# A change to a kernel

A Trainium2 kernel in raw Bass. Each change is traced through the code before it is run; then its result is given, and at the end why.

## The inputs

From the reference program:

~~~python
kernel_name = 'mk_early_fusion_d1_tok_img768_r4_aaea8b'
~~~

The reference program's inputs, by name, type and shape:

~~~text
x: float32 [8, 3, 96, 96]
txt: float32 [8, 128, 192]
L0_tok_proj_w: float32 [192, 768]
L0_tok_proj_b: float32 [192]
L0_tok_pos_embed: float32 [1, 36, 192]
L0_attn_e: float32 [2, 512, 192]
L0_attn_p: float32 [2, 512, 192]
L0_attn_ln_w: float32 [192]
L0_attn_W_qk: float32 [12, 192]
L0_attn_W_o: float32 [192, 2304]
L0_attn_wte: float32 [50257, 192]
L0_ffn_ln_w: float32 [192]
L0_ffn_w_router: float32 [192, 16]
L0_ffn_wi: float32 [16, 192, 768]
L0_ffn_wo: float32 [16, 768, 192]
~~~

## The kernel

This version passes the check below. Parts that the changes do not touch are left out, as marked.

~~~python
import numpy as np
import concourse.bass as bass
from concourse import mybir
from contextlib import ExitStack
NBATCH, SEQ, EMB, HEADS = 8, 164, 192, 12
IMG = 36
EF = 2 * IMG
SA = 128
SB = SEQ - SA
EC = 96
E0, E1 = 128, EMB - 128
HB = 3
# ... lines 13 to 16 left out
SLOTS = NBATCH + NBT
# ... lines 18 to 21 left out
NSLOT = 4
VOCAB = 50257
WR = 14
# ... lines 25 to 47 left out
GROUPS = [(0, 8), (8, 9), (9, 10), (10, 11)]
STAGE = [(0, 9), (9, SLOTS)]
def program(nc, patches, projw, projb, pos, txtA, txtB, txtBp, wqk, lnw, lnc, wte, wo_attn,
# ... lines 51 to 57 left out
    with ctx:
# ... lines 59 to 62 left out
        def sem(name):
            return ctx.enter_context(nc.semaphore(name))
# ... lines 65 to 70 left out
        H = sb("H", [128, SLOTS, EMB])
        hB = sb("hB", [SB, NBATCH, EMB])
# ... lines 73 to 76 left out
        wr_sb = sb("wr_sb", [EC, 2, EXP])
        rstd = sb("rstd", [128, 2, NBATCH])
        nmr = sb("nmr", [128, 2, NBATCH])
# ... lines 80 to 82 left out
        zT = sb("zT", [EC, 2, SEQ])
        w2 = sb("w2", [EC, 2, HEADS])
        Awf = sb("AwA", [128, 2 * HEADS * SA])
        AwA, AwB = Awf[0:EC, :].rearrange("p (k h s) -> p k h s", k=2, h=HEADS), sb("AwB", [EC, 2, HEADS, SB])
        PA, PB = sb("PA", [128, HEADS, SA]), sb("PB", [HB * SB, NG, SEQ])
        PTA = [sb(f"PTA{x}", [128, HEADS, SA], f32r) for x in "HL"]
        PTB0, PTB1 = ([sb(f"PTB{i}{x}", [128, HEADS, SB], f32r) for x in "HL"] for i in range(2))
        negmax, lsum, rn = sb("negmax", [128, 16]), sb("lsum", [128, 16]), sb("rn", [128, 16])
        rinv = sb("rinv", [128, 16])
        oTA, oTB = sb("oTA", [128, WCH, SA]), sb("oTB", [128, WCH, NBATCH * SB])
        wbuf = sb("wbuf", [128, WBUF * WR * EMB])
        wchunk = [wbuf[:, i * WR * EMB:(i + 1) * WR * EMB] for i in range(WBUF)]
        WIN, WON = 2 * FC * 128, FC * EMB
        wx = [sb(f"wx{q}", [128, WIN + WON]) for q in range(NSLOT)]
        wi_sb = [w[0:EC, 0:WIN].rearrange("p (k c m) -> p k c m", k=2, c=FC) for w in wx]
        wo_x = [w[:, WIN:WIN + WON].rearrange("p (c e) -> p c e", c=FC) for w in wx]
        wtail = sb("wtail", [WTAIL, EMB])
        plain = wx[0][:, :]
        psums = wx[1][:, 0:WPLAIN * EMB]
# ... lines 102 to 111 stand in the diff
        nT = wbuf[0:EC, 0:2 * SLOTS * 128].rearrange("p (k n) -> p k n", k=2)
        pay = sb("pay", [128, SLOTS, DW])
        payf = pay[:, :, :].rearrange("p j w -> p (j w)")
        mat32 = payf[:, 0:NMAT * 128]
        norm, base = pay[:, :, D_X:D_X + EMB], pay[:, :, D_BASE:D_BASE + EMB]
        drow = H[:, :, :]
        xb = [Awf[0:T, q * DW:(q + 1) * DW] for q in range(XBUF)]
        ysb = [paf[0:T, p * EMB:(p + 1) * EMB] for p in range(2)]
        yrow = [sb(f"yrow{p}", [T, 1], i32) for p in range(2)]
        xT = paf[0:EC, 2 * EMB:2 * EMB + 2 * T].rearrange("p (k n) -> p k n", k=2)
        hT = Awf[:, XBUF * DW:XBUF * DW + FC * T].rearrange("p (c n) -> p c n", c=FC)
        fst = sb("fst", [128, SLOTS, 6])
        fmv = sb("fmv", [128, SLOTS, 2])
        var = sb("var", [128, 2, SLOTS])
        rsq, nwt = sb("rsq", [128, 2, SLOTS]), sb("nwt", [128, 2, SLOTS])
# ... lines 127 to 142 left out
        ln96, one = sb("ln96", [EC, 2]), sb("one", [128, 1])
# ... lines 144 to 146 left out
        bS = [pb("bS0"), pb("bS1")]
        bT = [pb("bT0"), pb("bT1")]
        bO = [pb("bO0"), pb("bO1")]
        bE = pb("bE")
        bJ = pb("bJ")
        cst_in, cst2_in, mat_in, pat_in, txt_in, hb_in, pos_in, w_in, late_in, wo_in = (sem(n) for n in
            ("cst_in", "cst2_in", "mat_in", "pat_in", "txt_in", "hb_in", "pos_in", "w_in", "late_in", "wo_in"))
        wte_in = [sem(f"wte_in{i}") for i in range(WBUF)]
        wte_first = sem("wte_first")
        plain_in, plain_used = sem("plain_in"), sem("plain_used")
# ... lines 157 to 163 stand in the diff
        t_ready, t_used = sem("t_ready"), sem("t_used")
        o_ready, o_used, e_ready, e_used = (sem(n) for n in ("o_ready", "o_used", "e_ready", "e_used"))
        j_ready, j_used, jb_ready = sem("j_ready"), sem("j_used"), sem("jb_ready")
        acc_ready, avg_sum, avg_ready, c_ready, c_used = (sem(n) for n in ("acc_ready", "avg_sum", "avg_ready", "c_ready", "c_used"))
        tl_used, vl_ready, vz_ready = (sem(n) for n in ("tl_used", "vl_ready", "vz_ready"))
        rinv_ready, w2_ready = sem("rinv_ready"), sem("w2_ready")
        var_ready, pow_ready, basepar_ready, base_ready = (sem(n) for n in ("var_ready", "pow_ready", "basepar_ready", "base_ready"))
        norm_ready, nT_sum, nT_ready, lg_ready, le_ready, lx_ready = (sem(n) for n in
            ("norm_ready", "nT_sum", "nT_ready", "lg_ready", "le_ready", "lx_ready"))
        oh_ready, rank_ready, kp_ready, grank_ready, pos_ready, tab_ready = (sem(n) for n in
            ("oh_ready", "rank_ready", "kp_ready", "grank_ready", "pos_ready", "tab_ready"))
        jb_used, hc_ready = sem("jb_used"), sem("hc_ready")
        be_ready, be_row = sem("be_ready"), sem("be_row")
        ohz_ready, zero_ready, zero_done, scattered = sem("ohz_ready"), sem("zero_ready"), sem("zero_done"), sem("scattered")
        wi_in, wox_in = ([sem(f"{n}{p}") for p in range(NSLOT)] for n in ("wi_in", "wox_in"))
        x_in = [sem(f"x_in{q}") for q in range(XBUF)]
        xT_sum, xT_ready = sem("xT_sum"), sem("xT_ready")
        h0_sum, h1_sum, h0_ready, h1_ready, y_sum, y_ready = (sem(n) for n in
            ("h0_sum", "h1_sum", "h0_ready", "h1_ready", "y_sum", "y_ready"))
        y_out = [sem(f"y_out{p}") for p in range(2)]
        drop_ready, drop_out, pool_seq, ones_ready = (sem(n) for n in ("drop_ready", "drop_out", "pool_seq", "ones_ready"))
        even_stored, odd_stored = sem("even_stored"), sem("odd_stored")
        def is0(b):
            return isinstance(b, int) and b == 0
# ... lines 188 to 204 left out
        def pt_round(q, x, bank):
            if q < 3:
                return PTA[x][:, 4 * q:4 * q + 4, :], bank[:, 0:4 * SA].rearrange("p (h s) -> p h s", h=4)
            if q == 3:
                return PTB0[x][:, :, :], bank[:, 0:HEADS * SB].rearrange("p (h s) -> p h s", h=HEADS)
            return PTB1[x][0:SB, :, :], bank[0:SB, 0:HEADS * SB].rearrange("p (h s) -> p h s", h=HEADS)
        def o_round(b, g):
            if g < 3:
                return oTA[:, 4 * g:4 * g + 4, :], bO[g % 2][:, 0:4 * SA].rearrange("p (h s) -> p h s", h=4)
            return oTB[:, 0:HEADS, ds(b * SB, SB)], bO[1][:, 0:HEADS * SB].rearrange("p (h s) -> p h s", h=HEADS)
        def e_round(b, g):
            if g < 3:
                return oTA[:, HEADS + 2 * g:HEADS + 2 * g + 2, :], bE[:, 0:2 * SA].rearrange("p (h s) -> p h s", h=2)
            return oTB[:, HEADS:WCH, ds(b * SB, SB)], bE[:, 0:6 * SB].rearrange("p (h s) -> p h s", h=6)
# ... lines 219 to 223 left out
        BANK = (1, 0, 0, 1, 0)
# ... lines 225 to 229 left out
        def _(sp):
            def plain_loads(sp):
                for n in range(WPLAIN):
                    if n:
                        sp.wait_ge(plain_used, 4 * n)
# ... lines 235 to 245 stand in the diff
            sp.dma_start(H[0:BP, NBATCH:SLOTS, :], txtBp).then_inc(late_in, 16)
            sp.dma_start(cst2[:], cst2_d[:, 0:C_MAT]).then_inc(cst2_in, 16)
            sp.dma_start(wtail[:], wte[VOCAB - WTAIL:VOCAB, :]).then_inc(wtail_in, 16)
            sp.dma_start(mat32, cst2_d[:, C_MAT:NCST2]).then_inc(mat_in, 16)
            plain_loads(sp)
            for w in wte_in:
                sp.wait_ge(w, 16 * ((WCHUNKS - WPLAIN) // WBUF - 1))
            sp.wait_ge(zero_ready, 1)
            for n in range(XROWS // (ZB * T)):
                sp.dma_start(xd[n * ZB * T:(n + 1) * ZB * T, :].rearrange("(p n) e -> p n e", n=ZB),
                             zeros[0:T, :].unsqueeze(1).to_broadcast([T, ZB, DW])).then_inc(zero_done, 16)
            def weights(e, q):
                sp.dma_start(wi_sb[q], wi[ds(e, 1)].rearrange("x p k c m -> (x p) k c m")).then_inc(wi_in[q], 16)
                sp.dma_start(wo_x[q], wo[ds(e, 1)].rearrange("x p c e -> (x p) c e")).then_inc(wox_in[q], 16)
            for q in range(2, NSLOT):
                weights(q, q)
            sp.wait_ge(acc_ready, 1)
            for q in range(2):
                weights(q, q)
            sp.wait_ge(scattered, 16 * SLOTS)
            for q in range(XBUF - 1):
                rows(sp, q, q)
            nb = count_blocks(sp)
            def block_loads(i, q, extra):
                b = i * XBUF + q
                if extra:
                    with sp.If(b + NSLOT < nb):
                        e = sp.value_load(beI[0:1, ds(b + NSLOT - EXP, 1)], min_val=0, max_val=EXP - 1)
                        sp.wait_ge(y_sum, b + 1)
                        weights(e, q)
                else:
                    sp.wait_ge(y_sum, b + 1)
# ... lines 278 to 285 left out
            with sp.If(EXP < nb):
                block_loads(EXP // XBUF - 1, XBUF - 1, True)
                with sp.Fori(EXP // XBUF, (MAXB + XBUF - 1) // XBUF) as i:
                    for q in range(XBUF):
                        with sp.If(i * XBUF + q + 1 < nb):
                            block_loads(i, q, True)
            sp.wait_ge(y_out[0], (nb + 1) // 2 * 16)
            sp.sem_inc(even_stored, 1)
            sp.wait_ge(y_out[1], nb // 2 * 16)
            sp.sem_inc(odd_stored, 1)
            sp.wait_ge(drop_out, 16 * SLOTS)
        @block.gpsimd
        def _(pool):
# ... lines 299 to 309 left out
            nc.gpsimd.memset(zeros[:], 0.0).then_inc(pool_step, 1)
            pool.wait_ge(pool_step, 2)
            nc.gpsimd.memset(zeros[:, D_ROW:D_ROW + 1], float(BIG)).then_inc(zero_ready, 1)
            def rsqrt(y, x, k):
# ... lines 314 to 320 stand in the diff
                    hs, ss, dst = (slice(4 * g, 4 * g + 4), slice(0, SA), AwA) if g < 3 else (slice(0, HEADS), slice(SA, SEQ), AwB)
                    for k in ks:
                        o = dst[:, k, hs, :]
                        nc.gpsimd.tensor_tensor(o, zT[:, k, ss].unsqueeze(1).to_broadcast(list(o.shape)),
                                                w2[:, k, hs].unsqueeze(2).to_broadcast(list(o.shape)),
                                                ALU.mult).then_inc(aw_ready, 1)
            def add_wte(c, s, before):
                if is0(before):
# ... lines 329 to 332 left out
                pool.dma_start(wchunk[s], wv[:, ds(c, 1), :].rearrange("p c x -> p (c x)"), accum_op=ALU.add,
                               max_dma_last_dim=WR * EMB * 4 // 2).then_inc(wte_in[s], 16)
            def add_wte_nth(i, r):
                add_wte(6 * i + r + WBUF, r % 2, 3 * i + r // 2)
            def normalise(b, rounds=range(SPR)):
                for r in rounds:
                    pool.wait_ge(rn_ready, SPR * b + r + 1)
                    if r < 3:
                        t, q = PA[:, 4 * r:4 * r + 4, :], rn[:, 4 * r:4 * r + 4]
                    else:
                        q0 = 2 * (r - 3)
# ... lines 344 to 357 stand in the diff
                    if r is not None and k < 3:
                        add_wte_nth(i, r + k)
                    if k == 0:
                        weigh(b + 1, t_before(b, "z") + 1, (0, 1), (0, 1))
                    elif k == 1:
                        weigh(b + 1, t_before(b, "z") + 1, (0, 1), (2,))
# ... lines 364 to 366 left out
                    elif k == 2:
                        normalise(b + 1, (1,))
                        weigh(b + 1, t_before(b, "z") + 1, (0, 1), (3,))
# ... lines 370 to 373 left out
            def add_mean():
                pool.wait_ge(c_used, 1)
                pool.wait_ge(j_used, NBATCH - 2)
                nc.gpsimd.tensor_tensor(H[:, 0:NBATCH, :], H[:, 0:NBATCH, :], cN[:, :].unsqueeze(1).to_broadcast([128, NBATCH, EMB]),
# ... lines 378 to 384 stand in the diff
            iteration(NBATCH - 2, 0, None)
            normalise(LAST, range(3, SPR))
            for g in range(1, len(GROUPS)):
                ffn_rsqrt(g)
# ... lines 389 to 397 left out
            for B, (k0, k1) in enumerate(STAGE):
                pool.wait_ge(pos_ready, B + 1)
                pool.wait_ge(base_ready, k1)
                for j in range(k0, k1):
# ... lines 402 to 408 left out
                pool.wait_ge(y_ready, i * XBUF + q + 1)
                pool.sem_inc(pool_seq, 1)
                to_out(ysb[q % 2], yrow[q % 2][:, 0:1], y_out[q % 2])
            for_blocks(pool, nb, block_step)
# ... lines 413 to 419 stand in the diff
                act.dma_start(dst, src).then_inc(w_in, 16)
            for dst, src in ((lncol[:], lnc), (flnb[:], flnw), (wr_sb[:], wrt)):
                act.dma_start(dst, src).then_inc(late_in, 16)
            act.wait_ge(cst_in, 16)
# ... lines 424 to 435 stand in the diff
                                     ACT.Copy).then_inc(t_used, 1)
            def values(b):
                act.wait_ge(z_ready, 2 * (b + 1))
                if not is0(b):
                    act.wait_ge(e_ready, 4 * b)
                for v, z, n in ((vA, zA, 128), (vB, zB, SB)):
                    nc.scalar.activation(v[0][0:n, 0:E0], z[0:n, 0:E0], ACT.Copy)
                    nc.scalar.activation(v[0][0:n, E0 + E1:E0 + 2 * E1], z[0:n, E0:EMB], ACT.Copy).then_inc(v_ready, 1)
            def exps(b, rounds):
                for r in rounds:
                    act.wait_ge(max_ready, SPR * b + r + 1)
                    bank = bS[r % 2]
                    if r < 3:
                        for j in range(4):
                            h = 4 * r + j
                            last = nc.scalar.activation(PA[:, h, :], bank[:, j * SA:(j + 1) * SA], ACT.Exp,
                                                        bias=negmax[:, h:h + 1], accum_out=lsum[:, h:h + 1])
                    else:
                        for j in range(2):
                            q = 2 * (r - 3) + j
                            last = nc.scalar.activation(PB[:, q, :], bank[0:HB * SB, j * SEQ:(j + 1) * SEQ], ACT.Exp,
                                                        bias=negmax[0:HB * SB, 12 + q:13 + q],
                                                        accum_out=lsum[0:HB * SB, 12 + q:13 + q])
                    last.then_inc(exp_ready, 1)
            def t_copy(b, q):
                act.wait_ge(t_ready, t_before(b, q) + 1)
                dst, src = pt_round(q, 0, bT[BANK[q]])
                nc.scalar.activation(dst, src, ACT.Copy).then_inc(t_used, 1)
            def o_copy(b, g):
                act.wait_ge(o_ready, 4 * b + g + 1)
                dst, src = o_round(b, g)
                nc.scalar.activation(dst, src, ACT.Copy, scale=lncol[:, 0:1]).then_inc(o_used, 1)
# ... lines 468 to 488 left out
            act.wait_ge(w2_ready, 1)
            act.wait_ge(t_used, 1)
            for h in range(HEADS):
# ... lines 492 to 497 stand in the diff
            act.wait_ge(late_in, 16 * 4)
            iteration(0)
            iteration(1)
            act.wait_ge(mat_in, 16)
            nc.scalar.activation(mat[:, :, :].rearrange("p m s -> p (m s)"), mat32, ACT.Copy).then_inc(mat_ready, 1)
            with act.Fori(2, LAST) as b:
                iteration(b)
            def bases(g):
                act.wait_ge(basepar_ready, g + 1)
                for k in range(*GROUPS[g]):
                    nc.scalar.activation(base[:, k, :], H[:, ORD[k], :], ACT.Identity, bias=nmb[:, k:k + 1],
                                         scale=rsq1[:, k:k + 1]).then_inc(base_ready, 1)
            def nt_copy(done, k, j0, bank):
                act.wait_ge(nT_sum, done)
                nc.scalar.activation(nT[:, k, j0 * 128:(j0 + 4) * 128], bank[0:EC, 0:512], ACT.Copy).then_inc(nT_ready, 1)
            def nt_slot(done, j, bank):
                act.wait_ge(nT_sum, done)
                nc.scalar.activation(nT[:, :, j * 128:(j + 1) * 128], bank[0:EC, 0:256].rearrange("p (k n) -> p k n", k=2),
                                     ACT.Copy).then_inc(nT_ready, 1)
            def lx_exp(B):
                k0, k1 = STAGE[B]
                act.wait_ge(le_ready, B + 1)
                nc.scalar.activation(lx[:, k0:k1, :], lg[:, k0:k1, :], ACT.Exp).then_inc(lx_ready, 1)
# ... lines 521 to 544 left out
            def hidden(b):
                act.wait_ge(h0_sum, b + 1)
                nc.scalar.activation(hT[:, 0:4, :], bO[0][:, 0:4 * T].rearrange("p (c n) -> p c n", c=4), ACT.Relu).then_inc(h0_ready, 1)
# ... lines 548 to 572 left out
        def _(dve):
            chain = [0]
            def link(ins):
                chain[0] += 1
                ins.then_inc(dve_step, 1)
                dve.wait_ge(dve_step, chain[0])
            def newton(x, y, t):
                link(nc.vector.tensor_tensor(t, y, y, ALU.mult))
                link(nc.vector.tensor_tensor(t, t, x, ALU.mult))
                link(nc.vector.tensor_scalar(t, t, -0.5, 1.5, ALU.mult, ALU.add))
                link(nc.vector.tensor_tensor(y, y, t, ALU.mult))
            nc.vector.memset(ones[:], 1.0).then_inc(ones_ready, 1)
            nc.vector.memset(one[:], 1.0)
            nc.vector.memset(oneX[:], 1.0)
            nc.vector.memset(H[BP:128, NBATCH:SLOTS, :], 0.0).then_inc(ohz_ready, 1)
            link(nc.vector.memset(mv[:, :, :, :].rearrange("p a b c -> p (a b c)"), 1.0))
# ... lines 589 to 611 stand in the diff
                link(last)
                for b in range(b0, b1):
                    last = nc.vector.bn_aggr(mv[:, 0, b, :], st6[:, 0, b, :])
                link(last)
                nc.vector.tensor_scalar(nmr[:, :, b0:b1], mv[:, :, b0:b1, 1], 1.0 + eps, eps * eps, ALU.mult, ALU.add).then_inc(var_ready, 1)
            def factors(b0, b1, k):
                x, y, t = nmr[:, :, b0:b1], rstd[:, :, b0:b1], nwz[:, :, b0:b1]
                dve.wait_ge(pow_ready, k)
# ... lines 620 to 629 stand in the diff
                nc.vector.tensor_scalar(zB[0:SB, :], hB[:, ds(b, 1), :].rearrange("p b e -> p (b e)"), rstd[0:SB, 1, ds(b, 1)],
                                        nmr[0:SB, 1, ds(b, 1)], ALU.mult, ALU.add).then_inc(z_ready, 1)
            def row_max(b, r):
                dve.wait_ge(score_ready, SPR * b + r + 1)
                if r < 3:
                    nc.vector.tensor_reduce(negmax[:, 4 * r:4 * r + 4], bS[r % 2][:, :].rearrange("p (h s) -> p h s", h=4),
                                            X, ALU.max, negate=True).then_inc(max_ready, 1)
                else:
                    q = 12 + 2 * (r - 3)
                    nc.vector.tensor_reduce(negmax[0:HB * SB, q:q + 2], bS[r % 2][0:HB * SB, 0:2 * SEQ].rearrange("p (h s) -> p h s", h=2),
                                            X, ALU.max, negate=True).then_inc(max_ready, 1)
            def row_factor(b, r):
                dve.wait_ge(exp_ready, SPR * b + r + 1)
                n, q0, q1, c = (128, 4 * r, 4 * r + 4, C_NA) if r < 3 else (HB * SB, 6 + 2 * r, 8 + 2 * r, C_NB)
# ... lines 644 to 646 left out
            def t_low(b, q):
                dve.wait_ge(t_used, t_before(b, q) + 1)
                dst, src = pt_round(q, 1, bT[BANK[q]])
                nc.vector.tensor_tensor(dst, src, pt_round(q, 0, bT[0])[0], ALU.subtract).then_inc(tl_used, 1)
# ... lines 651 to 654 left out
            def value_low(b):
                dve.wait_ge(v_ready, 2 * (b + 1))
                for v, z, n in ((vA, zA, 128), (vB, zB, SB)):
# ... lines 658 to 661 left out
            def plain_sum(b, k):
                dve.wait_ge(plain_in, 16 * (b + 1))
                q = slice(k * EMB // 4, (k + 1) * EMB // 4)
                nc.vector.tensor_reduce(psums.rearrange("p (n e) -> p n e", e=EMB)[:, ds(b, 1), q].rearrange("p n e -> p (n e)"),
                                        plain.rearrange("p (r e) -> p e r", e=EMB)[:, q, :], X, ALU.add).then_inc(plain_used, 1)
            def wo_sum(i):
                c = ds(i * WSC, WSC)
                nc.vector.tensor_reduce(ws[:, 0, c], wo_sb[:, 0:HEADS, c].rearrange("p h e -> p e h"), X, ALU.add)
                nc.vector.tensor_reduce(ws[:, 1, c], wo_sb[:, HEADS:WCH, c].rearrange("p h e -> p e h"), X, ALU.add).then_inc(ws_ready, 1)
            def plain_total():
                dve.wait_ge(plain_used, 4 * WPLAIN)
                dve.wait_ge(wtail_in, 16)
                link(nc.vector.tensor_reduce(wsum[:, :], psums.rearrange("p (n e) -> p e n", e=EMB), X, ALU.add))
                link(nc.vector.tensor_tensor(wsum[0:WTAIL, :], wsum[0:WTAIL, :], wtail[:, :], ALU.add))
            def slot_total(s):
                dve.wait_ge(wte_in[s], 16 * ((WCHUNKS - WPLAIN) // WBUF - 1))
                for k in range(2):
                    q = slice(k * EMB // 2, (k + 1) * EMB // 2)
                    last = nc.vector.tensor_reduce(wfold[:, q], wchunk[s].rearrange("p (r e) -> p e r", e=EMB)[:, q, :], X, ALU.add)
                link(last)
                last = nc.vector.tensor_tensor(wsum[:, :], wsum[:, :], wfold[:, :], ALU.add)
# ... lines 683 to 686 left out
            def residual_b(i):
                dve.wait_ge(jb_ready, i + 1)
                j = NBATCH + i
                nc.vector.tensor_tensor(H[0:BP, j, :], JBANK[i][0:BP, 0:EMB], H[0:BP, j, :], ALU.add).then_inc(jb_used, 1)
                dve.wait_ge(jb_used, i + 1)
            def residual(b):
                dve.wait_ge(j_ready, b + 1)
                row = H[:, ds(b, 1), :].rearrange("p b e -> p (b e)")
# ... lines 695 to 703 stand in the diff
                                    w2[:, 0, :].unsqueeze(2).to_broadcast([EC, HEADS, SB]), ALU.mult).then_inc(awB0_ready, 1)
# ... lines 705 to 716 stand in the diff
                row_max(b, 4)
                row_factor(b, 3)
                row_factor(b, 4)
            def iteration(b):
                t_low(b, 0)
                t_low(b, 1)
                b_rows(b)
                e_copy(b, 0)
                t_low(b, 2)
                e_copy(b, 1)
# ... lines 727 to 732 stand in the diff
                t_low(b, 4)
                row_max(b + 1, 1)
                plain_sum(b, 2)
                e_copy(b, 3)
# ... lines 737 to 743 left out
                if not is0(b):
# ... lines 745 to 750 left out
            def mean():
                dve.wait_ge(avg_sum, 1)
                nc.vector.tensor_scalar(avg[:, :], bJ[:, 0:2], 1.0 / VOCAB, None, ALU.mult).then_inc(avg_ready, 1)
            def mean_rows():
                dve.wait_ge(c_ready, 1)
                link(nc.vector.tensor_copy(cS[:, :], bJ[:, 0:EMB]))
                nc.vector.tensor_scalar(cN[:, :], bJ[:, 0:EMB], cst[:, C_NA:C_NA + 1], -1.0, ALU.mult, ALU.mult).then_inc(c_used, 1)
                for i in range(NBT):
                    last = nc.vector.scalar_tensor_tensor(H[:, NBATCH + i, :], cS[:, :], cst[:, C_NBP + i:C_NBP + i + 1],
                                                          H[:, NBATCH + i, :], ALU.mult, ALU.add)
                link(last)
            def row_stats(k0, k1):
                for k in range(k0, k1):
                    last = nc.vector.bn_stats(fst[:, k, :], H[:, ORD[k], :])
                link(last)
            def variance(g):
                k0, k1 = GROUPS[g]
                for k in range(k0, k1):
                    last = nc.vector.bn_aggr(fmv[:, k, :], fst[:, k, :])
                link(last)
                v = fmv[:, k0:k1, 1]
                link(nc.vector.tensor_scalar(var[:, 0, k0:k1], v, 1e-5, None, ALU.add))
# ... lines 773 to 779 stand in the diff
                    last = nc.vector.tensor_scalar(norm[:, k, :], H[:, ORD[k], :], fmv[:, k, 0:1], rsq[:, 1, k:k + 1],
                                                   ALU.subtract, ALU.mult)
                link(last)
            def weighted(g):
                k0, k1 = GROUPS[g]
                nc.vector.tensor_tensor(norm[:, k0:k1, :], norm[:, k0:k1, :],
                                        flnb[:, :].unsqueeze(1).to_broadcast([128, k1 - k0, EMB]), ALU.mult).then_inc(norm_ready, 1)
                link(nc.vector.tensor_scalar(rsq1[:, k0:k1], rsq[:, 0, k0:k1], 1.0, None, ALU.add))
                nc.vector.scalar_tensor_tensor(nmb[:, k0:k1], fmv[:, k0:k1, 0], -1.0, rsq[:, 0, k0:k1], ALU.mult,
# ... lines 789 to 795 left out
            def routed(B):
                (k0, k1), s = STAGE[B], STAGE[B][1] - STAGE[B][0]
                bc = [128, s, EXP]
                dve.wait_ge(lg_ready, B + 1)
                logits = bS[1][:, k0 * EXP:k1 * EXP].rearrange("p (j x) -> p j x", j=s)
                em = cst2[:, C_EM:C_EM + EXP].unsqueeze(1).to_broadcast(bc)
                l, t = part(lg, B), part(l1, B)
                link(nc.vector.tensor_reduce(part(lmax, B), logits, X, ALU.max))
                nc.vector.tensor_tensor(l, logits, part(lmax, B).unsqueeze(2).to_broadcast(bc), ALU.subtract).then_inc(le_ready, 1)
# ... lines 805 to 807 left out
                textB = [k for k in KB if k0 <= k < k1]
                link(nc.vector.memset(lidx[BP:128, textB[0]:textB[-1] + 1], float(BIG)))
                nc.vector.tensor_tensor(part(oh, B), em, part(lidx, B).unsqueeze(2).to_broadcast(bc), ALU.is_equal).then_inc(oh_ready, 1)
# ... lines 811 to 822 left out
            def place(B):
# ... lines 824 to 837 left out
                if B:
                    link(nc.vector.tensor_tensor(bex[:, :], cum[:, :, :].rearrange("p t x -> p (t x)"),
                                                 cst2[:, C_BI:C_BI + 1].to_broadcast([128, 2 * EXP]), ALU.is_le))
                    nc.vector.tensor_reduce(beC[:, :], bex[:, :], X, ALU.add).then_inc(be_ready, 1)
# ... lines 842 to 856 left out
                nc.vector.tensor_tensor(part(posI, B), part(drop, B), part(posF, B), ALU.add).then_inc(pos_ready, 1)
# ... lines 858 to 936 left out
            nc.vector.tensor_scalar(nbI[:, 0:1], cum[0:1, 1, EXP - 1:EXP], 1.0 / T, EXP + 0.25, ALU.mult, ALU.add).then_inc(tab_ready, 1)
            dve.wait_ge(base_ready, SLOTS)
            for j in range(SLOTS):
                n = 128 if ORD[j] < NBATCH else BP
                nc.vector.scalar_tensor_tensor(drow[0:n, ORD[j], :], norm[0:n, j, :], pay[0:n, j, D_RP:D_RP + 1], base[0:n, j, :], ALU.mult, ALU.add)
            link(nc.vector.scalar_tensor_tensor(dropF[:, :], kept[:, :], float(BIG), pay[:, :, D_ROW], ALU.mult, ALU.add))
            nc.vector.tensor_copy(dropI[:, :], dropF[:, :]).then_inc(drop_ready, 1)
            def xt_copy(b):
                dve.wait_ge(xT_sum, b + 1)
                nc.vector.tensor_copy(xT, bT[1][0:EC, 0:2 * T].rearrange("p (k n) -> p k n", k=2)).then_inc(xT_ready, 1)
            nb = count_blocks(dve)
            xt_copy(0)
            def block_step(i, q):
                b, p = i * XBUF + q, q % 2
                dve.wait_ge(h1_sum, b + 1)
                nc.vector.tensor_scalar(hT[:, 4:6, :], bO[1][:, 0:2 * T].rearrange("p (c n) -> p c n", c=2), 0.0, None,
                                        ALU.max).then_inc(h1_ready, 1)
                xt_copy(b + 1)
                if q >= 2 or not is0(i):
# ... lines 956 to 958 left out
                nc.vector.scalar_tensor_tensor(ysb[p], bE[0:T, 0:EMB], xb[q][:, D_RP:D_RP + 1], xb[q][:, D_BASE:D_BASE + EMB],
                                               ALU.mult, ALU.add).then_inc(y_ready, 1)
            for_blocks(dve, nb, block_step)
        @block.tensor
        def _(pe):
            SPLIT = ((0, 0), (1, 0), (0, 1))
            def mm(o, l, r, start=True, stop=True):
                return nc.tensor.matmul(o, l, r, start=start, stop=stop, skip_group_check=True)
            def stay_warm(bank, n):
# ... lines 968 to 995 stand in the diff
            def z_transpose(b, par):
                pe.wait_ge(z_ready, 2 * (b + 1))
                pe.wait_ge(cst_in, 16)
                for k in range(2):
                    nc.tensor.transpose(bT[par][0:EC, k * SEQ:k * SEQ + SA], zA[:, k * EC:(k + 1) * EC], ident)
                    last = nc.tensor.transpose(bT[par][0:EC, k * SEQ + SA:k * SEQ + SA + 128], zB[:, k * EC:(k + 1) * EC], ident)
                last.then_inc(t_ready, 1)
            def score(b, r, first=False):
                bank = bS[r % 2]
                if is0(b):
                    pe.wait_ge(aw0_ready, min(r + 1, 3))
                    pe.wait_ge(aw_ready, min(r + 1, 4))
                    if r >= 3:
                        pe.wait_ge(awB0_ready, 1)
                else:
                    pe.wait_ge(aw_ready, 8 * b - 4 + min(2 * r + 2, 8))
                if not first:
                    pe.wait_ge(exp_ready, SPR * b + max(r - 1, 0))
                if r < 3:
                    mm(bank[:, :].rearrange("p (h s) -> p h s", h=4), idb[:, :], mask4, True, False)
                    for j in range(4):
                        for k in range(2):
                            last = mm(bank[:, j * SA:(j + 1) * SA], AwA[:, k, 4 * r + j, :], zT[:, k, 0:SA], False, k == 1)
                else:
                    mm(bank[0:HS, 0:2 * SEQ].rearrange("p (h s) -> p h s", h=2), idb[0:HS, 0:HS], mask2, True, False)
                    for j in range(2):
                        q = 2 * (r - 3) + j
                        for k in range(2):
                            last = mm(bank[0:HS, j * SEQ:(j + 1) * SEQ], AwB[:, k, HB * q:HB * (q + 1), :].rearrange("p h s -> p (h s)"), zT[:, k, :], False, k == 1)
                last.then_inc(score_ready, 1)
            def p_transpose(b, q):
# ... lines 1027 to 1034 left out
                bank = bT[BANK[q]]
                if q < 3:
                    for j in range(4):
                        last = nc.tensor.transpose(bank[:, j * SA:(j + 1) * SA], PA[:, 4 * q + j, :], ident)
                else:
                    for g in range(NG):
                        if q == 3:
                            last = nc.tensor.transpose(bank[:, g * HS:(g + 1) * HS], PB[:, g, 0:SA], ident[0:HS, 0:HS])
                        else:
                            last = nc.tensor.transpose(bank[0:SB, g * HS:(g + 1) * HS], PB[:, g, SA:SEQ], ident[0:HS, 0:HS])
                last.then_inc(t_ready, 1)
            def value(b, g):
# ... lines 1047 to 1053 stand in the diff
                elif g > 1:
                    pe.wait_ge(o_used, 4 * b + g - 1)
                pe.wait_ge(tl_used, 5 * b + (g + 1 if g < 3 else 5))
                o = bO[g % 2]
                for i, (x, y) in enumerate(SPLIT):
                    if g < 3:
                        last = mm(o[:, :].rearrange("p (h s) -> p h s", h=4), vA[x][:, 0:E0], PTA[y][:, 4 * g:4 * g + 4, :], i == 0, i == 2)
                    else:
                        oo = o[:, 0:HEADS * SB].rearrange("p (h s) -> p h s", h=HEADS)
                        mm(oo, vA[x][:, 0:E0], PTB0[y][:, :, :], i == 0, False)
                        last = mm(oo, vB[x][:, 0:E0], PTB1[y][:, :, :], False, i == 2)
                last.then_inc(o_ready, 1)
                if g or not is0(b):
                    pe.wait_ge(e_used, 4 * b + g)
                for odd in range(2):
                    part = slice(E0 + (1 - odd) * E1, E0 + (3 - odd) * E1)
                    for i, (x, y) in enumerate(SPLIT):
                        first, final = odd == 0 and i == 0, odd == 1 and i == 2
                        if g < 3:
                            last = mm(bE[:, 0:2 * SA].rearrange("p (h s) -> p h s", h=2), vA[x][:, part],
                                      PTA[y][:, 4 * g + odd:4 * g + 4:2, :], first, final)
                        else:
                            ee = bE[:, 0:6 * SB].rearrange("p (h s) -> p h s", h=6)
                            mm(ee, vA[x][:, part], PTB0[y][:, odd:HEADS:2, :], first, False)
                            last = mm(ee, vB[x][:, part], PTB1[y][:, odd:HEADS:2, :], False, final)
                last.then_inc(e_ready, 1)
            def project(b, c0, c1):
                if c0 == 0:
                    pe.wait_ge(wo_in, 16)
                    if not is0(b):
# ... lines 1084 to 1086 left out
                for c in range(c0, c1):
                    last = mm(bJ[:, 0:EMB], oTA[:, c, :], wo_sb[:, c, :], c == 0, c == WCH - 1)
                if c1 == WCH:
                    last.then_inc(j_ready, 1)
            def b_scores(b):
# ... lines 1092 to 1097 stand in the diff
                    p_transpose(b, 1)
                    score(b, 4)
# ... lines 1100 to 1111 stand in the diff
                mm(bJ[:, 0:1], wsum[:, 0:E0], one[:, :])
                mm(bJ[0:E1, 1:2], wsum[:, E0:EMB], one[:, :])
                mm(bJ[E1:128, 1:2], wsum[:, E0:EMB], one[:, :]).then_inc(avg_sum, 1)
            def mean_projected():
                pe.wait_ge(avg_ready, 1)
                pe.wait_ge(ws_ready, NBATCH - 2)
                for k in range(2):
                    last = mm(bJ[:, 0:EMB], avg[:, k:k + 1].to_broadcast([128, 128]), ws[:, k, :], k == 0, k == 1)
                last.then_inc(c_ready, 1)
            def project_b(i, c0=0, c1=WCH):
# ... lines 1122 to 1127 left out
                for c in range(c0, c1):
                    last = mm(JBANK[i][0:BP, 0:EMB], oTB[:, c, i * BP:(i + 1) * BP], wo_sb[:, c, :], c == 0, c == WCH - 1)
                if c1 == WCH:
                    last.then_inc(jb_ready, 1)
            def iteration(b, final=False):
                start(b)
                if final:
                    project_b(0)
# ... lines 1136 to 1142 stand in the diff
                    pe.wait_ge(jb_used, 2)
                value(b, 0)
                p_transpose(b, 2)
                if final:
# ... lines 1147 to 1150 left out
                score(b + 1, 0)
# ... lines 1152 to 1156 left out
                score(b + 1, 1)
                value(b, 3)
                project(b, 4, 10)
                score(b + 1, 2)
# ... lines 1161 to 1165 left out
            def logits(j0, j1, done):
                pe.wait_ge(nT_ready, done)
                for j in range(j0, j1):
                    for k in range(2):
                        last = mm(bS[1][:, j * EXP:(j + 1) * EXP], nT[:, k, j * 128:(j + 1) * 128], wr_sb[:, k, :], k == 0, k == 1)
# ... lines 1171 to 1252 left out
            mm(bS[0][0:1, 0:MAXB], beC[:, 0:1], ident[:, 0:MAXB]).then_inc(be_row, 1)
# ... lines 1254 to 1261 left out
            def block_step(i, q):
# ... lines 1263 to 1265 left out
                for c in range(FC):
                    bank, cc = (bO[0], c) if c < 4 else (bO[1], c - 4)
# ... lines 1268 to 1348 left out
~~~

## The check

Each version is built for the chip and then run in the instruction-level simulator with its race detector on. The run must end, and the outputs must be finite and agree with the reference within bounds. A version can fail by a data race, a semaphore race, a deadlock, NaN or inf, wrong values, a read of memory that it has not written, or a refusal by the build. The simulator fills memory that was never written with NaN and refuses most reads of bytes that still belong to an earlier tile.

## Change 1, to the kernel above

~~~diff
--- before.py
+++ after.py
@@ -102,10 +102,10 @@
         WSC = EMB // (NBATCH - 2)
         wfold = wx[1][:, WPLAIN * EMB:(WPLAIN + 1) * EMB]
         cS, cN = sb("cS", [128, EMB]), sb("cN", [128, EMB])
-        pat_sb = Awf[:, 0:6 * 288].rearrange("p (k n) -> p k n", k=6)
-        pw_sb = Awf[:, 1728:1728 + 6 * EMB].rearrange("p (k e) -> p k e", k=6)
+        pat_sb = wx[2][:, 0:6 * 288].rearrange("p (k n) -> p k n", k=6)
+        pw_sb = wx[3][:, 0:6 * EMB].rearrange("p (k e) -> p k e", k=6)
         paf = PA[:, :, :].rearrange("p h s -> p (h s)")
-        embT = paf[0:EC, 0:576].rearrange("p (k n) -> p k n", k=2)
+        embT = wx[3][0:EC, 6 * EMB:6 * EMB + 576].rearrange("p (k n) -> p k n", k=2)
         posb, pbb = cS[0:IMG, :], cN[0:IMG, :]
         st6 = sb("st6", [128, 2, NBATCH, 6])
         mv = sb("mv", [128, 2, NBATCH, 2])
@@ -157,7 +157,7 @@
         wtail_in, wte_added, dve_step, pool_step = (sem(n) for n in ("wtail_in", "wte_added", "dve_step", "pool_step"))
         emb_ready, embT_ready, tok_ready, tok_added = (sem(n) for n in ("emb_ready", "embT_ready", "tok_ready", "tok_added"))
         z_ready, v_ready, aw_ready, aw0_ready, awB0_ready = (sem(n) for n in ("z_ready", "v_ready", "aw_ready", "aw0_ready", "awB0_ready"))
-        ws_ready = sem("ws_ready")
+        ws_ready, txt2_in = sem("ws_ready"), sem("txt2_in")
         bf_ready, mat_ready = sem("bf_ready"), sem("mat_ready")
         score_ready, max_ready, exp_ready, rn_ready, p_ready = (sem(n) for n in
             ("score_ready", "max_ready", "exp_ready", "rn_ready", "p_ready"))
@@ -235,11 +235,13 @@
                     sp.dma_start(plain, wv[:, WCHUNKS - WPLAIN + n, :]).then_inc(plain_in, 16)
             sp.dma_start(pw_sb, projw).then_inc(pat_in, 16)
             sp.dma_start(pat_sb, patches).then_inc(pat_in, 16)
-            sp.dma_start(H[IMG:128, 0:NBATCH, :], txtA).then_inc(txt_in, 16)
+            sp.dma_start(hB[:], txtB).then_inc(hb_in, 16)
+            sp.dma_start(H[IMG:128, 0:2, :], txtA[:, 0:2, :], max_dma_last_dim=EMB * 4).then_inc(txt_in, 16)
+            sp.dma_start(H[IMG:128, 2:NBATCH, :], txtA[:, 2:NBATCH, :], max_dma_last_dim=6 * EMB).then_inc(txt2_in, 16)
             sp.wait_ge(cst_in, 16)
             sp.wait_ge(hb_in, 16)
             sp.wait_ge(pos_in, 32)
-            sp.wait_ge(txt_in, 16)
+            sp.wait_ge(txt2_in, 16)
             sp.dma_start(wo_sb[:, :, :], wo_attn).then_inc(wo_in, 16)
             for s in range(WBUF):
                 sp.dma_start(wchunk[s], wv[:, s, :]).then_inc(wte_first, 16)
@@ -314,7 +316,8 @@
                 pool.wait_ge(var_ready, k)
                 nc.gpsimd.tensor_tensor(y, x, mhalf[0:y.shape[0], 0:x.shape[1] * x.shape[2]].rearrange("p (a b) -> p a b", a=2),
                                         ALU.pow).then_inc(pow_ready, 1)
-            rsqrt(rstd[:, :, 0:2], nmr[:, :, 0:2], 1)
+            for b in range(2):
+                rsqrt(rstd[:, :, b:b + 1], nmr[:, :, b:b + 1], b + 1)
             def weigh(b, n, ks, gs=range(4)):
                 pool.wait_ge(t_used, n)
                 for g in gs:
@@ -344,14 +347,13 @@
                         t, q = PB[:, q0:q0 + 2, :], rn[0:HB * SB, 12 + q0:14 + q0]
                     nc.gpsimd.tensor_tensor(t, t, q.unsqueeze(2).to_broadcast(list(t.shape)), ALU.mult).then_inc(p_ready, 1)
             pool.wait_ge(w2_ready, 1)
-            weigh(0, 1, (1,), range(3))
-            rsqrt(rstd[:, :, 2:NBATCH], nmr[:, :, 2:NBATCH], 2)
-            weigh(0, 1, (1,), (3,))
+            weigh(0, 1, (1,))
             normalise(0, range(1))
             add_wte(2, 0, 0)
             normalise(0, range(1, 2))
             add_wte(3, 1, 0)
             normalise(0, range(2, 3))
+            rsqrt(rstd[:, :, 2:NBATCH], nmr[:, :, 2:NBATCH], 3)
             def iteration(b, i, r):
                 normalise(b, range(3, SPR))
                 for k in range(4):
@@ -378,7 +380,7 @@
                                         ALU.add).then_inc(hc_ready, 1)
             def ffn_rsqrt(g):
                 k0, k1 = GROUPS[g]
-                rsqrt(rsq[:, :, k0:k1], var[:, :, k0:k1], 3 + g)
+                rsqrt(rsq[:, :, k0:k1], var[:, :, k0:k1], 4 + g)
             with pool.Fori(0, (NBATCH - 2) // 2) as i:
                 iteration(2 * i, i, 2)
                 iteration(2 * i + 1, i, 5)
@@ -413,7 +415,6 @@
         @block.scalar
         def _(act):
             act.dma_start(cst[:], cst_d).then_inc(cst_in, 16)
-            act.dma_start(hB[:], txtB).then_inc(hb_in, 16)
             for dst, src in ((posb, pos), (pbb, projb)):
                 act.dma_start(dst, src).then_inc(pos_in, 16)
             for dst, src in ((w2[:], wqk), (ln96[:], lnw)):
@@ -424,12 +425,10 @@
             nc.scalar.activation(idb[:], ident, ACT.Copy).then_inc(bf_ready, 1)
             nc.scalar.activation(maskA[:], cst[:, C_MA:C_MA + SA], ACT.Copy).then_inc(bf_ready, 1)
             nc.scalar.activation(maskB[:], cst[:, C_MB:C_MB + SEQ], ACT.Copy).then_inc(bf_ready, 1)
-            act.wait_ge(emb_ready, 1)
-            nc.scalar.activation(embT[:, :, 0:EF], bT[1][0:EC, 0:256].rearrange("p (k n) -> p k n", k=2)[:, :, 0:EF],
-                                 ACT.Copy).then_inc(embT_ready, 1)
-            for k in range(2):
-                act.wait_ge(emb_ready, k + 2)
+            def emb_copy(k):
+                act.wait_ge(emb_ready, k + 1)
                 nc.scalar.activation(embT[:, k, EF:NBATCH * IMG], bO[k][0:EC, EF:NBATCH * IMG], ACT.Copy).then_inc(embT_ready, 1)
+            emb_copy(0)
             def zt_copy(n, par):
                 act.wait_ge(t_ready, n)
                 nc.scalar.activation(zT[:, :, :], bT[par][0:EC, 0:2 * SEQ].rearrange("p (k s) -> p k s", k=2),
@@ -492,6 +491,7 @@
                 last = nc.scalar.activation(AwA[:, 0, h, :], zT[:, 0, 0:SA], ACT.Copy, scale=w2[:, 0, h:h + 1])
                 if h % 4 == 3:
                     last.then_inc(aw0_ready, 1)
+            emb_copy(1)
             act.wait_ge(vz_ready, 9)
             values(0)
             exps(0, range(3))
@@ -589,23 +589,27 @@
             eps = 1e-5
             def add_patches(j):
                 dve.wait_ge(tok_ready, j + 1)
-                bank = (bT[0], bE, bJ, bO[1])[j]
-                nc.vector.tensor_tensor(H[0:IMG, 2 * j:2 * j + 2, :],
-                                        bank[0:IMG, 0:2 * EMB].rearrange("p (b e) -> p b e", b=2),
-                                        posb.unsqueeze(1).to_broadcast([IMG, 2, EMB]), ALU.add).then_inc(tok_added, 1)
+                b, m = (j, 1) if j < 2 else (2 * (j - 1), 2)
+                bank, c = (bT[1], j * EMB) if j < 2 else ((bE, bJ, bO[1])[j - 2], 0)
+                nc.vector.tensor_tensor(H[0:IMG, b:b + m, :],
+                                        bank[0:IMG, c:c + m * EMB].rearrange("p (b e) -> p b e", b=m),
+                                        posb.unsqueeze(1).to_broadcast([IMG, m, EMB]), ALU.add).then_inc(tok_added, 1)
                 dve.wait_ge(tok_added, j + 1)
-            dve.wait_ge(hb_in, 16)
-            for b in range(NBATCH):
-                last = nc.vector.bn_stats(st6[0:SB, 1, b, :], hB[:, b, :])
-            link(last)
-            for b in range(NBATCH):
-                nc.vector.bn_aggr(mv[0:SB, 1, b, :], st6[0:SB, 1, b, :])
+            def text_stats(b0, b1):
+                for b in range(b0, b1):
+                    last = nc.vector.bn_stats(st6[0:SB, 1, b, :], hB[:, b, :])
+                link(last)
+                for b in range(b0, b1):
+                    last = nc.vector.bn_aggr(mv[0:SB, 1, b, :], st6[0:SB, 1, b, :])
+                link(last)
             dve.wait_ge(pos_in, 16 * 2)
             link(nc.vector.tensor_tensor(posb, posb, pbb, ALU.add))
             dve.wait_ge(w_in, 16 * 2)
             link(nc.vector.tensor_tensor(w2[:, :, :], w2[:, :, :], ln96[:, :].unsqueeze(2).to_broadcast([EC, 2, HEADS]), ALU.mult))
             link(nc.vector.tensor_tensor(w2[:, :, :], w2[:, :, :], w2[:, :, :], ALU.mult))
             nc.vector.tensor_scalar(w2[:, :, :], w2[:, :, :], float(EMB) ** -0.5, None, ALU.mult).then_inc(w2_ready, 1)
+            dve.wait_ge(hb_in, 16)
+            text_stats(0, 2)
             def variances(b0, b1):
                 for b in range(b0, b1):
                     last = nc.vector.bn_stats(st6[:, 0, b, :], H[:, b, :])
@@ -620,10 +624,12 @@
                 newton(x, y, t)
                 link(nc.vector.tensor_scalar(x, mv[:, :, b0:b1, 0], -1.0, None, ALU.mult))
                 link(nc.vector.tensor_tensor(x, x, y, ALU.mult))
+            dve.wait_ge(txt_in, 16)
             add_patches(0)
-            dve.wait_ge(txt_in, 16)
-            variances(0, 2)
-            factors(0, 2, 1)
+            variances(0, 1)
+            add_patches(1)
+            variances(1, 2)
+            factors(0, 1, 1)
             def z(b):
                 nc.vector.tensor_scalar(zA[:, :], H[:, ds(b, 1), :].rearrange("p b e -> p (b e)"), rstd[:, 0, ds(b, 1)],
                                         nmr[:, 0, ds(b, 1)], ALU.mult, ALU.add).then_inc(z_ready, 1)
@@ -695,9 +701,8 @@
                 nc.vector.tensor_tensor(row, bJ[:, 0:EMB], row, ALU.add).then_inc(j_used, 1)
             dve.wait_ge(vz_ready, 3)
             z(0)
-            for j in range(1, 4):
-                add_patches(j)
-            variances(2, NBATCH)
+            text_stats(2, NBATCH)
+            factors(1, 2, 2)
             row_max(0, 0)
             dve.wait_ge(t_used, 1)
             nc.vector.tensor_tensor(AwB[:, 0, :, :], zT[:, 0, SA:SEQ].unsqueeze(1).to_broadcast([EC, HEADS, SB]),
@@ -705,12 +710,16 @@
             row_max(0, 1)
             row_factor(0, 0)
             value_low(0)
+            add_patches(2)
             row_factor(0, 1)
             row_max(0, 2)
             dve.wait_ge(t_ready, 1)
             z(1)
+            add_patches(3)
+            add_patches(4)
             row_factor(0, 2)
-            factors(2, NBATCH, 2)
+            dve.wait_ge(txt2_in, 16)
+            variances(2, NBATCH)
             dve.wait_ge(late_in, 16 * 4)
             def b_rows(b):
                 row_max(b, 3)
@@ -727,6 +736,8 @@
                 e_copy(b, 2)
                 plain_sum(b, 0)
                 row_max(b + 1, 0)
+                if is0(b):
+                    factors(2, NBATCH, 3)
                 plain_sum(b, 1)
                 t_low(b, 3)
                 row_factor(b + 1, 0)
@@ -773,7 +784,7 @@
                 nc.vector.tensor_scalar(var[:, 1, k0:k1], v, 1.0 + 1e-6, 1e-11, ALU.mult, ALU.add).then_inc(var_ready, 1)
             def row_scales(g):
                 k0, k1 = GROUPS[g]
-                dve.wait_ge(pow_ready, 3 + g)
+                dve.wait_ge(pow_ready, 4 + g)
                 newton(var[:, :, k0:k1], rsq[:, :, k0:k1], nwt[:, :, k0:k1])
             def centre(k0, k1):
                 for k in range(k0, k1):
@@ -968,28 +979,25 @@
                 for _ in range(n):
                     mm(bank[:, :], ones[:, :], ones[:, :].unsqueeze(1).to_broadcast([128, 4, 128]))
             pe.wait_ge(ones_ready, 1)
-            stay_warm(bS[0], 14)
+            stay_warm(bS[0], 17)
             pe.wait_ge(pat_in, 32)
             def embed(o, k2, n0, n1):
                 for k in range(6):
                     last = mm(o, pw_sb[:, k, k2 * EC:(k2 + 1) * EC], pat_sb[:, k, n0:n1], k == 0, k == 5)
                 return last
+            def embed_rows(b):
+                for k in range(6):
+                    last = mm(bT[1][0:IMG, b * EMB:(b + 1) * EMB], pat_sb[:, k, b * IMG:(b + 1) * IMG], pw_sb[:, k, :], k == 0, k == 5)
+                last.then_inc(tok_ready, 1)
             def token_transpose(j):
-                bank = (bT[0], bE, bJ, bO[1])[j]
+                bank = (bE, bJ, bO[1])[j - 1]
                 for c in range(4):
                     b, k = 2 * j + c // 2, c % 2
                     last = nc.tensor.transpose(bank[0:IMG, c * EC:(c + 1) * EC], embT[:, k, b * IMG:(b + 1) * IMG], ident[0:EC, 0:EC])
                 last.then_inc(tok_ready, 1)
-            embed(bT[1][0:EC, 0:EF], 0, 0, EF)
-            embed(bT[1][0:EC, 128:128 + EF], 1, 0, EF).then_inc(emb_ready, 1)
+            embed_rows(0)
+            embed_rows(1)
             embed(bO[0][0:EC, EF:NBATCH * IMG], 0, EF, NBATCH * IMG).then_inc(emb_ready, 1)
-            pe.wait_ge(cst_in, 16)
-            pe.wait_ge(embT_ready, 1)
-            token_transpose(0)
-            embed(bO[1][0:EC, EF:NBATCH * IMG], 1, EF, NBATCH * IMG).then_inc(emb_ready, 1)
-            pe.wait_ge(embT_ready, 3)
-            for j in range(1, 4):
-                token_transpose(j)
             HS = HB * SB
             mask4 = maskA[:, :].unsqueeze(1).to_broadcast([128, 4, SA])
             mask2 = maskB[0:HS, :].unsqueeze(1).to_broadcast([HS, 2, SEQ])
@@ -1047,7 +1055,7 @@
                 if g == 0:
                     pe.wait_ge(vl_ready, 2 * (b + 1))
                     if is0(b):
-                        pe.wait_ge(tok_added, 4)
+                        pe.wait_ge(tok_added, 5)
                         pe.wait_ge(vz_ready, 9)
                     else:
                         pe.wait_ge(o_used, 4 * b)
@@ -1092,6 +1100,8 @@
                 score(b, 3)
                 score(b, 4)
             def start(b):
+                if is0(b):
+                    pe.wait_ge(tok_added, 2)
                 p_transpose(b, 0)
                 if is0(b):
                     score(b, 3)
@@ -1100,12 +1110,16 @@
                 else:
                     p_transpose(b, 1)
                     b_scores(b)
-            stay_warm(bS[0], 6)
+            stay_warm(bS[0], 3)
             z_transpose(0, 0)
-            stay_warm(bS[0], 6)
+            embed(bO[1][0:EC, EF:NBATCH * IMG], 1, EF, NBATCH * IMG).then_inc(emb_ready, 1)
             pe.wait_ge(bf_ready, 3)
-            for r in range(3):
-                score(0, r, r < 2)
+            score(0, 0, True)
+            pe.wait_ge(embT_ready, 2)
+            for j in range(1, 4):
+                token_transpose(j)
+            score(0, 1, True)
+            score(0, 2)
             def wte_mean():
                 pe.wait_ge(acc_ready, 1)
                 pe.wait_ge(j_used, NBATCH - 2)
@@ -1136,7 +1150,7 @@
                     project_b(1)
                 pe.wait_ge(tl_used, 5 * b + 1)
                 if is0(b):
-                    pe.wait_ge(tok_added, 4)
+                    pe.wait_ge(tok_added, 5)
                 z_transpose(b + 1, 1)
                 if final:
                     wte_mean()
~~~

### Trace

1. Hunks in order.
 - Views: `pat_sb` moves to wx[2], and `pw_sb` and `embT` to wx[3].
 - New semaphore `txt2_in`.
 - SP: `hB` load moves here from ACT; the txtA load is split into batches 0:2 (`txt_in`) and 2:8 (`txt2_in`).
 - Pool: rsqrt for batches 0 and 1 separately (k=1, 2); batches 2:8 become k=3, after `normalise(0, range(2, 3))`; ffn k becomes 4+g.
 - ACT: the `hB` load and the first `embT` copy go; `emb_copy(0)` comes early, `emb_copy(1)` after the AwA loop.
 - DVE: `add_patches` gets five steps, with bT[1] used twice, then bE, bJ, bO[1]; `text_stats`, `variances` and `factors` are split.
 - PE: `embed_rows` writes bT[1]; the k=1 embed and the token transposes move later; `tok_added` waits become 2 and 5.

2. Space in the views. FC is 6 (hT columns 0:4 and 4:6), so a wx row is 2·6·128 + 6·192 = 2688 fp32. `pat_sb` takes 1728. `pw_sb` takes 1152, and `embT` takes 1152..1728. All fit without overlap. `embT` columns 0:72 are no longer written, but `token_transpose(1..3)` reads batches 2 to 7, which are columns 72:288, all filled by the two emb copies.

3. Can SP overwrite wx[2] or wx[3] too early? `weights(q, q)` for q=2, 3 follows `sp.wait_ge(w, 16 * (...))` on both wte_in. The pool issues those accumulating DMAs only after `normalise`, and the later ones inside its loop, behind exps, scores and transposes. PE issues scores 1 and 2 after the token transposes, so the readers are finished. AwA and PA lose their old aliases, which removes hazards.

4. txtA split. H[36:128, 0:2] raises `txt_in`, waited before `add_patches(0)`, and `variances(0, 1)` follows. H[36:128, 2:8] raises `txt2_in`, waited before `variances(2, NBATCH)`. DVE writes only rows 0:36 there, so the bytes are disjoint. The pieces of 768 and 1152 bytes divide their rows of 1536 and 4608. SP's later waits still get increments from ACT (cst_in, pos_in) or from its own queue (hb_in, txt2_in).

5. var_ready and pow_ready counts. `variances(0,1)`, `(1,2)`, `(2,8)` give var_ready 1, 2, 3. Pool waits 1, 2, 3 in order and gives pow_ready 1, 2, 3. DVE waits 1, 2, 3 in `factors`. The FFN stage g raises var_ready to 4+g, and both `rsqrt(..., 4 + g)` and `row_scales` use 4+g. The counts agree. Pool's powers for column 1 and DVE's newton on column 0 touch elements 1, 9 against 0, 8: disjoint.

6. Does k=3 deadlock? Pool waits for rn_ready 3, which `row_factor(0, 2)` raises; DVE then waits `txt2_in` and raises var_ready 3. DVE next needs pow_ready 3 only inside `iteration(0)`, after `row_max(1, 0)`. PE's `score(1, 0)` needs Aw for batch 1 from `weigh(b + 1, ...)`, in pool iteration 0, after rsqrt 3; rsqrt 3 depends only on var_ready 3, already raised. No cycle. The place of z(2) is in lines left out, so its order against these factors is not printed.

7. Text statistics. `text_stats(0, 2)` runs after `hb_in` and before `variances(0, 1)`, links both steps, and `mv` was set to 1.0 beforehand. `text_stats(2, NBATCH)` precedes `variances(2, NBATCH)`. The same-engine links hold.

8. PE start chain. tok_ready goes 1, 2 (rows), then 3, 4, 5 (transposes). For j=2 `b=2`, bank bE; j=3 `b=4`, bJ; j=4 `b=6`, bO[1]. `token_transpose(1)` uses index 0, bE, batches 2 and 3. They match. `emb_ready` 1 is bO[0], 2 is bO[1]; `embT_ready` 2 precedes the transpose into bO[1], so ACT's read has ended. ACT's `emb_copy(1)` needs PE's second embed, which needs only z_transpose. DVE's `row_max(0, 1)` needs score 1, behind embT_ready 2; ACT does not wait for DVE there beyond w2_ready. No cycle.

9. Later uses of the banks. `p_transpose(0, 0)` writes bT[BANK[0]] = bT[1]; `pe.wait_ge(tok_added, 2)` precedes it, so both DVE reads of bT[1] are done. `value(0, 0)` waits tok_added 5, covering bE and bO[1]; bJ is covered by the same wait. `z_transpose(0, 0)` takes bT[0], which no longer holds tokens.

10. The inside of the bT[1] pair. PE issues
 `mm(bT[1][0:IMG, b * EMB:(b + 1) * EMB], ...)`
 six times for b=0 and raises tok_ready to 1, then at once six times for b=1. DVE's `add_patches(0)` does `dve.wait_ge(tok_ready, 1)` and reads `bank[0:IMG, 0:192]` of bT[1]. PE writes columns 192:384 of that bank, on partitions 0:36, the same quadrants 0 and 1. Is anything between them? DVE waits tok_ready 1 and txt_in 16, and neither tells that `embed_rows(1)` has ended. PE waits for nothing between the two calls. If txt_in has arrived, the read starts when the first group ends, under the second group's six matmuls.

11. Are disjoint columns enough? The Trainium skill, in "PSUM — Partial Sum Buffer", says a TensorE write and a VectorE read in one bank and quadrant at the same time raise PSUM_COLLISION even when their columns are disjoint, and that guarding must go by bank and quadrant. The late txt_in could hide it in time, because that load follows pw, pat and hB on SP; but DMA arrival orders nothing against PE. The previous version had one increment after both writes to bT[1], and put each token pair in its own bank, so this pattern is new.

12. Does the second first_mm harm values? It clears only has_written bits of bT[1]; group 0 has ended and its data stay. `embed_rows` gives patches by projection, [36, 192], the same layout as the transposed form. Values are right if the read is not disturbed.

13. Weighing. Semaphore counts, aliases, shapes and waits elsewhere close. One fault stands: `add_patches(0)` reads bT[1] while `embed_rows(1)` may write it, with no order between them. It lies in the prologue and would be met before anything else. The remaining doubt is whether the detector counts an access to disjoint columns of one bank, or only an overlap in time. The forecast is a failure by a PSUM bank conflict.

Verdict before the run: it fails with a data race (chance of passing: 36 in 100).

### Result

The version failed with a data race.

~~~text
PsumBankConflict: PSUM bank conflict (core 0): DVE READ(bT1) and the earlier PE WRITE(bT1) both use PSUM bank 3, partitions 0-31, and nothing orders them: the earlier instruction is PE instruction #29 and engine DVE is only synchronized with PE instructions through #23.
Prior Instruction I-2388 :  PE Matmult out=[dt.float32@bT1_set+192:[[512, 36], [1, 192]]] in=[dt.float32@wx3_set+960:[[2688, 128], [1, 192]], dt.float32@wx2_set+1476:[[2688, 128], [1, 36]]] start_tensor_calc=False stop_tensor_calc=True tile_size=(128, 64) tile_position=(0, 0)  update:S[tok_ready]++1
Current Instruction I-1379 : DVE TensorTensor wait:S[tok_ready]>=1 out=[dt.float32@H_set:[[2112, 36], [1, 192]]] in=[dt.float32@bT1_set:[[512, 36], [1, 192]], dt.float32@cS_set:[[192, 36], [1, 192]]] op=AluOpType.add  update:S[tok_added]++1
~~~

## Trying a fix

Step 10 found it: DVE I-1379 reads columns 0:192 of bT1 after `tok_ready` 1 (PE #23), while PE #29, closing `embed_rows(1)` at +192, is unordered. The first two `add_patches` must await 2; the DVE wait costs PE nothing and keeps the shared bank.

~~~diff
--- before.py
+++ after.py
@@ -589,5 +589,5 @@
             eps = 1e-5
             def add_patches(j):
-                dve.wait_ge(tok_ready, j + 1)
+                dve.wait_ge(tok_ready, max(j + 1, 2))
                 b, m = (j, 1) if j < 2 else (2 * (j - 1), 2)
                 bank, c = (bT[1], j * EMB) if j < 2 else ((bE, bJ, bO[1])[j - 2], 0)
~~~

`add_patches(0)` now starts after the last matmul into bT[1], and PE's next write there waits for `tok_added` 2. Later steps still wait for 3, 4 and 5, each in its own bank. After raising 1, PE raises 2 without waiting for DVE, so no deadlock arises. The remaining risk is a second fault hidden by the first, likely in the late factors for batches 2 to 7 or in left-out lines. Chance of passing: 85 in 100.

The patched version passed the check.

The pass confirms the order that `max(j + 1, 2)` adds; the patched version was not run on a chip. The patch cures the fault and gives up the overlap of `add_patches(0)` with `embed_rows(1)`. A separate bank for batch 1 would keep it. "Costs PE nothing" is too strong: `z_transpose(0, 0)` waits for `z_ready` 2, which `z(0)` raises after both DVE reads of `bT[1]`, so a later DVE read can hold PE there.

## Why change 1 failed

The Trainium skill's page "PSUM — Partial Sum Buffer" decides the case: two engines must be ordered per bank and 32-partition quadrant, whatever the columns. Before the change, `emb_ready` rose only after the second write to `bT[1]`. On a chip an overlap would give PSUM_COLLISION, status 1004 and mostly wrong read data; a late `txt_in` may hide it but orders nothing.

The trace in hindsight. The forecast was right, and for the right cause. Steps 10 and 11 decided it and hold. The message settles step 13's doubt: the checker counts disjoint columns of one bank as a conflict, and objects to missing order rather than to an observed overlap in time.

The pass of the patched version, which keeps the split loads, the `k` counts and the moved views, agrees with steps 2 to 9 as far as the simulator goes. Step 6 left the place of `z(2)` open, because those lines are not printed.

To carry over. When one PSUM hand-off is split into several increments, check that the pieces signalled separately do not share a bank and quadrant, or that the waits order each read there against every write to it: a reader released by the first increment can otherwise meet the writes of the next, even in other columns.
